# Graph attention over sorted edges with normalised node features, raw Bass

A Trainium2 kernel in raw Bass, and a series of changes to it. Each change is traced through the code, then its result is given.

Node features are centred by a matmul and squared and rectified on the scalar engine in 14 steps of 7 columns, while the gpsimd queue gathers chunks of the sorted destinations so that the vector engine can count node degrees; the projection follows, again in 14 steps. The main loop runs 248 blocks of 13 edges per partition: gathers fill four `slots`, the tensor engine forms edge logits in two PSUM banks, the vector engine scans running maxima and sums in the two halves of `V`, and the scalar engine writes the exponentials to PSUM and copies the state into `R` for storing. A tail joins nodes that span partitions, gathers each node's final state and adds the result to `x`. Five queues run independently; named semaphores order them across engines and DMAs, and drains order dependent instructions within an engine. Several buffers are reused under other names, such as `fill` in `eab`, `junk_a` and `junk_v` in `pen`, and the tail views in `V[:, 0]` and `R[:, 0]`.

## The inputs

The reference program's inputs, by name, type and shape:

~~~text
x: float32 [12500, 128]
src: int32 [412500]
dst: int32 [412500]
edge_attr_64: float32 [412500, 64]
L0_gnn_W_node: float32 [128, 128]
L0_gnn_W_edge: float32 [128, 64]
L0_gnn_a: float32 [4, 96]
~~~

## The kernel

This version passes the check below.

~~~python
import concourse.bass as bass
from concourse import mybir
from contextlib import ExitStack
P = 128
N = 12500
E = 412500
D = 128
H = 4
HD = 32
K = 64
W = 98
NP = P * W
T = 3224
KB = 13
BLOCKS = T // KB
PAIRS2 = BLOCKS // 2
SLOTS = 4
HB = HD + 1
VAL = H * HB
ROW = VAL + H
COL = KB + 1
CL = 512
CE = P * T // CL
SENTINEL = 16000
BIG = 2.0 ** 126
EPS = 1e-5
NG = 7
STEPS = W // NG
UN = 8
ITERS = BLOCKS // UN
RING = 8
PIECES = 8
PT = T // PIECES
def graph_attention_kernel(nc, x, x_t, src, dstf, dst16, lasts, ends, first, ea, w_node, w_node_t, a_blk, we2,
                           ident_c, centre_c, cols_c, out):
    fp32, bf16, i32, i16 = mybir.dt.float32, mybir.dt.bfloat16, mybir.dt.int32, mybir.dt.int16
    ALU = mybir.AluOpType
    ACT = mybir.ActivationFunctionType
    ds = bass.ds
    rows = nc.dram_tensor("rows_scratch", [NP, ROW], fp32).ap()
    tnode_d = nc.dram_tensor("tnode_scratch", [NP, H], fp32).ap()
    rest_d = nc.dram_tensor("rest_scratch", [NP, 1], fp32).ap()
    tdst_d = nc.dram_tensor("tdst_scratch", [P * T + NP, H], fp32).ap()
    state_d = nc.dram_tensor("state_scratch", [P * T + 1, ROW], fp32).ap()
    ctx = ExitStack()
    with ctx:
        def sb(name, shape, dt):
            return ctx.enter_context(nc.sbuf_tensor(name, shape, dt))
        def ps(name, cols):
            return ctx.enter_context(nc.psum_tensor(name, [P, cols], fp32))
        def sem(name):
            return ctx.enter_context(nc.semaphore(name))
        big = sb("big", [P, T * H], fp32)
        td = big[:, :].rearrange("p (t h) -> p t h", h=H)
        hT = big[:, 0:NP]
        xr = big[:, 0:NP].rearrange("p (w d) -> p w d", d=D)
        idx = sb("idx", [P, 2, SLOTS * KB], i32)
        slots = sb("slots", [P, SLOTS * KB, ROW], fp32)
        V = sb("V", [P, 2, ROW * COL], fp32)
        R = sb("R", [P, 2, KB, ROW], fp32)
        eab = sb("eab", [P, 2, KB * P], fp32)
        pen = sb("pen", [P, BLOCKS, H, COL], bf16)
        pen_a = sb("pen_a", [P, T], bf16)
        att = sb("att", [P, H * COL], fp32)
        z = sb("z", [P, H * KB], fp32)
        z2 = sb("z2", [P, H * KB], fp32)
        dm = sb("dm", [P, H * KB], fp32)
        D1 = sb("D1", [P, 2, H * KB], fp32)
        D2 = sb("D2", [P, 2, H * COL], fp32)
        w_att = sb("w_att", [P, 2 * H], fp32)
        w_ext = sb("w_ext", [P, D + 2 * H], fp32)
        w_raw = sb("w_raw", [P, D], fp32)
        we_raw = sb("we_raw", [P, 2 * K], fp32)
        a_sb = sb("a_sb", [P, 3 * H], fp32)
        ident = sb("ident", [P, P], fp32)
        centre = sb("centre", [P, P], fp32)
        cols = sb("cols", [P, W + 4], fp32)
        last_b = sb("last_b", [P, CL], fp32)
        half_n = sb("half_n", [P, W + 1], fp32)
        sgn = sb("sgn", [P, W + 1], fp32)
        chunk_i = sb("chunk_i", [P, W + 1], i32)
        within = sb("within", [P, W + 1], fp32)
        cnt = sb("cnt", [P, W + 1], fp32)
        deg = sb("deg", [P, W], fp32)
        none_f = sb("none_f", [P, W], fp32)
        pick = sb("pick", [P, W], fp32)
        put_i = sb("put_i", [P, W], i32)
        get_i = sb("get_i", [P, W], i32)
        rest = sb("rest", [P, W], fp32)
        tnode = sb("tnode", [P, W, H], fp32)
        rstd = sb("rstd", [P, W], fp32)
        var_s = sb("var_s", [P, W], fp32)
        minus_half = sb("minus_half", [P, W], fp32)
        ones = sb("ones", [P, 1], fp32)
        zero_row = sb("zero_row", [1, ROW], fp32)
        ends_s = sb("ends_s", [P, 4], fp32)
        first_i = sb("first_i", [P, 1], i32)
        t_first = sb("t_first", [P, H], fp32)
        x_first = sb("x_first", [P, D], fp32)
        rest_first = sb("rest_first", [P, 1], fp32)
        s_first = sb("s_first", [P, ROW], fp32)
        flag = sb("flag", [P, 8], fp32)
        fe_i = sb("fe_i", [P, 1], i32)
        fix_i = sb("fix_i", [P, 1], i32)
        assert UN % (2 * SLOTS) == 0 and BLOCKS % UN == 0 and T % PIECES == 0
        slot_flat = slots[:, :, :].rearrange("p a b -> p (a b)")
        sq = [slot_flat[:, k * NG * P:(k + 1) * NG * P] for k in range(2)]
        row_t = [slot_flat[:, 2 * NG * P + k * NG * ROW:2 * NG * P + (k + 1) * NG * ROW].rearrange("p (w r) -> p w r", r=ROW)
                 for k in range(2)]
        ring = V[:, :, :].rearrange("p a b -> p (a b)").bitcast(i16)[:, 0:RING * CE].rearrange("p (a b) -> p a b", b=CE)
        v_tail = V[:, 0, :]
        dst_s = R[:, :, :, :].rearrange("p a b c -> p (a b c)")[:, 0:T]
        fill = eab[:, :, :].rearrange("p a b -> p (a b)")[:, 0:T]
        junk = pen[:, :, :, :].rearrange("p a b c -> p (a b c)")
        junk_a = [junk[:, k * CL:(k + 1) * CL] for k in range(9)]
        junk_v = [junk[:, 9 * CL + k * CE:9 * CL + (k + 1) * CE] for k in range(RING)]
        junk_w = V[:, 1, :].bitcast(bf16)[:, 0:T]
        A = ps("A", 2048)
        ps_ae = [ps("ae0", 512), ps("ae1", 512)]
        ps_w = ps("wexp", 512)
        ps_x = ps("extra", 512)
        a_all = A[:, 0:VAL * COL]
        w_exp = [ps_w[:, 0:H * KB], ps_x[:, 0:H * KB]]
        var_p = [ps_x[:, 0:W // 2], ps_w[:, 0:W // 2]]
        centred = [A[:, k * 1024:k * 1024 + NG * P] for k in range(2)]
        WE = D + 2 * H
        proj = [(0, 3, ps_ae[0]), (3, 6, ps_ae[1]), (6, 7, ps_w)]
        loaded_x = [sem(f"loaded_x{k}") for k in range(STEPS)]
        loaded_w, loaded_ends, loaded_dst, loaded_lasts = (
            sem("loaded_w"), sem("loaded_ends"), sem("loaded_dst"), sem("loaded_lasts"))
        filled, tdst_filled, zeroed, zero_stored = sem("filled"), sem("tdst_filled"), sem("zeroed"), sem("zero_stored")
        half_done, w_done, w_copied, consts = sem("half_done"), sem("w_done"), sem("w_copied"), sem("consts")
        centre_done, squared, var_done, var_copied, rstd_done, projected, rows_ready = (
            sem("centre_done"), sem("squared"), sem("var_done"), sem("var_copied"), sem("rstd_done"),
            sem("projected"), sem("rows_ready"))
        rows_stored = [sem(f"rows_stored{k}") for k in range(2)]
        chunk_ready, chunk_dma, chunk_used = sem("chunk_ready"), [sem(f"chunk_dma{k}") for k in range(RING)], sem("chunk_used")
        put_ready, tnode_stored, scattered, rest_ready, rest_stored = (
            sem("put_ready"), sem("tnode_stored"), sem("scattered"), sem("rest_ready"), sem("rest_stored"))
        pen_a_done, pen_set, pen_done, first_dma, flags_done = (
            sem("pen_a_done"), sem("pen_set"), sem("pen_done"), sem("first_dma"), sem("flags_done"))
        td_dma = [sem(f"td_dma{k}") for k in range(PIECES)]
        idx_dma = [sem(f"idx_dma{k}") for k in range(2)]
        ea_dma = [sem(f"ea_dma{k}") for k in range(2)]
        gather_dma = [sem(f"gather_dma{k}") for k in range(SLOTS)]
        store_dma = [sem(f"store_dma{k}") for k in range(2)]
        ae_done, logits_done, d_ready, w_ready, a_ready, val_done, scanned, copied = (
            sem("ae_done"), sem("logits_done"), sem("d_ready"), sem("w_ready"), sem("a_ready"), sem("val_done"),
            sem("scanned"), sem("copied"))
        end_packed, end_t, mf_done, fac_done, sf_done, end_back, fix_gather, fix_max, fix_exp, fix_ready, fix_dma = (
            sem("end_packed"), sem("end_t"), sem("mf_done"), sem("fac_done"), sem("sf_done"), sem("end_back"),
            sem("fix_gather"), sem("fix_max"), sem("fix_exp"), sem("fix_ready"), sem("fix_dma"))
        get_dma = [sem(f"get_dma{k}") for k in range(STEPS)]
        slots_taken = sem("slots_taken")
        em_done, group_done, stored = sem("em_done"), sem("group_done"), sem("stored")
        x_again = [sem(f"x_again{k}") for k in range(STEPS // 2)]
        block = ctx.enter_context(nc.Block())
        def after(eng, s, v):
            if not (isinstance(v, int) and v <= 0):
                eng.wait_ge(s, v)
        def loop(eng, body):
            for q in range(UN):
                body(0, q)
            with eng.Fori(1, ITERS) as it:
                for q in range(UN):
                    body(it, q)
        EB = ITERS * UN
        hk = lambda a: a.rearrange("p (h t) -> p h t", h=H)
        vcols = lambda k: V[:, k, :].rearrange("p (c t) -> p c t", t=COL)
        mcols = lambda k: V[:, k, VAL * COL:ROW * COL]
        def tail_views():
            f = {}
            o = 0
            def take(n, parts=P):
                nonlocal o
                a = v_tail[0:parts, o:o + n]
                o += n
                return a
            f["pk"], f["pm"] = take(VAL), take(VAL)
            f["pw"], f["mk"] = take(P), take(P)
            f["mf"], f["e1"], f["e2"], f["sf"] = take(P + 1), take(P), take(P), take(P + 1)
            f["nm"] = take(P)
            assert o <= ROW * COL
            r0 = R[:, 0, :, :].rearrange("p a b -> p (a b)")
            q = 0
            def more(n, parts=P):
                nonlocal q
                a = r0[0:parts, q:q + n]
                q += n
                return a
            f["mf4"], f["g1"], f["g2"], f["sf4"] = more(P + 1, H), more(P, H), more(P, H), more(P + 1, H)
            f["cf"] = more(ROW)
            f["fx"] = more(3 * H)
            f["em"] = [more(NG * H).rearrange("p (w h) -> p w h", h=H) for _ in range(2)]
            f["tmp"] = more(VAL)
            f["den"] = more(H)
            f["dg"] = more(NG * H)
            assert q <= KB * ROW
            return f
        @block.sync
        def _(sp):
            sp.dma_start(last_b[:, :], lasts.broadcast_to([P, CL])).then_inc(loaded_lasts, 16)
            sp.dma_start(cols[:, :], cols_c).then_inc(loaded_lasts, 16)
            for a, b in ((w_raw, w_node), (we_raw, we2), (a_sb, a_blk), (centre, centre_c), (ident, ident_c)):
                sp.dma_start(a[:, :], b).then_inc(loaded_w, 16)
            sp.dma_start(w_ext[:, 0:D], w_node_t).then_inc(loaded_w, 16)
            for g in range(STEPS):
                sp.dma_start(hT[:, g * NG * P:(g + 1) * NG * P], x_t[:, g * NG * P:(g + 1) * NG * P]).then_inc(loaded_x[g], 16)
            sp.dma_start(dst_s, dstf).then_inc(loaded_dst, 16)
            sp.dma_start(ends_s[:, :], ends).then_inc(loaded_ends, 16)
            sp.dma_start(first_i[:, :], first).then_inc(loaded_ends, 16)
            sp.wait_ge(zeroed, 1)
            sp.dma_start(state_d[P * T:P * T + 1, :], zero_row[:, :]).then_inc(zero_stored, 16)
            sp.wait_ge(filled, 1)
            td_rows = tdst_d[0:P * T, :].rearrange("(p t) h -> p (t h)", p=P)
            for k in range(H):
                sp.dma_start(td_rows[:, k * T:(k + 1) * T], fill).then_inc(tdst_filled, 16)
            sp.dma_start(idx[:, 0, :], src[:, 0:SLOTS * KB]).then_inc(idx_dma[0], 16)
            for g in range(STEPS):
                sp.wait_ge(rows_ready, g + 1)
                sp.dma_start(rows.rearrange("(p w) r -> p w r", p=P)[:, g * NG:(g + 1) * NG, :], row_t[g % 2]).then_inc(rows_stored[g % 2], 16)
                if g == 6:
                    sp.wait_ge(tdst_filled, 64)
                    for d in range(2):
                        sp.dma_start(eab[:, d, :], ea[d * P:(d + 1) * P, :]).then_inc(ea_dma[d], 16)
            sp.dma_start(tnode_d.rearrange("(p w) h -> p (w h)", p=P), tnode[:, :, :].rearrange("p w h -> p (w h)")).then_inc(tnode_stored, 16)
            sp.wait_ge(rest_ready, 1)
            sp.dma_start(rest_d.rearrange("(p w) a -> p (w a)", p=P), rest[:, :]).then_inc(rest_stored, 16)
            sp.wait_ge(scattered, 16 * W)
            for k in range(PIECES):
                a, b = k * PT * H, (k + 1) * PT * H
                sp.dma_start(big[:, a:b], td_rows[:, a:b]).then_inc(td_dma[k], 16)
            state_rows = state_d[0:P * T, :].rearrange("(p t) r -> p (t r)", p=P)
            def store(b, k):
                sp.wait_ge(copied, b + 1)
                sp.dma_start(state_rows[:, ds(b * (KB * ROW), KB * ROW)], R[:, k, :, :].rearrange("p t r -> p (t r)")).then_inc(store_dma[k], 16)
            def body(it, q):
                i = it * UN + q
                if q % SLOTS == 0:
                    j = it * 2 + q // SLOTS
                    after(sp, gather_dma[SLOTS - 1], j * (16 * KB))
                    sp.dma_start(idx[:, 1 - q // SLOTS, :], src[:, ds(j * (SLOTS * KB) + SLOTS * KB, SLOTS * KB)]).then_inc(idx_dma[1 - q // SLOTS], 16)
                if q % 2 == 0:
                    d = it * (UN // 2) + q // 2
                    sp.wait_ge(ae_done, d + 1)
                    sp.dma_start(eab[:, q // 2 % 2, :], ea[ds(d * P + 2 * P, P), :]).then_inc(ea_dma[q // 2 % 2], 16)
                if not (isinstance(i, int) and i == 0):
                    store(i - 1, 1 - q % 2)
            loop(sp, body)
            store(EB - 1, 1)
            sp.wait_ge(d_ready, EB)
            for m in range(STEPS // 2):
                a, b = m * 2 * NG, (m + 1) * 2 * NG
                sp.dma_start(xr[:, a:b, :], x.rearrange("(p w) d -> p w d", p=P)[:, a:b, :]).then_inc(x_again[m], 16)
            o = out[0:NP, :].rearrange("(p w) d -> p w d", p=P)
            for g in range(STEPS):
                sp.wait_ge(group_done, g + 1)
                sp.dma_start(o[:, g * NG:(g + 1) * NG, :], xr[:, g * NG:(g + 1) * NG, :]).then_inc(stored, 16)
            sp.wait_ge(stored, 16 * STEPS)
            sp.wait_ge(fix_dma, 16)
        @block.gpsimd
        def _(pool):
            def gather(buf, table, index, done):
                pool.indirect_dma_start(buf, None, table, bass.IndirectOffsetOnAxis(ap=index, axis=0)).then_inc(done, 16)
            def scatter(table, index, buf, done):
                pool.indirect_dma_start(table, bass.IndirectOffsetOnAxis(ap=index, axis=0), buf, None).then_inc(done, 16)
            nc.gpsimd.memset(minus_half[:, :], -0.5)
            pool.drain()
            pool.wait_ge(loaded_lasts, 32)
            nc.gpsimd.tensor_tensor(half_n[:, :], cols[:, 0:W + 1], minus_half[:, 0:1].broadcast_to([P, W + 1]), ALU.add).then_inc(half_done, 1)
            def rstd_of(part):
                a, b = part * W // 2, (part + 1) * W // 2
                pool.wait_ge(var_copied, part + 1)
                nc.gpsimd.tensor_tensor(rstd[:, a:b], var_s[:, a:b], minus_half[:, a:b], ALU.pow).then_inc(rstd_done, 1)
            for k in range(W + 1):
                if k % 9 == 0:
                    pool.wait_ge(chunk_ready, k // 9 + 1)
                if k >= RING:
                    pool.wait_ge(chunk_used, k - RING + 1)
                gather(ring[:, k % RING, :], dst16[:, :], chunk_i[:, k:k + 1], chunk_dma[k % RING])
            rstd_of(0)
            rstd_of(1)
            pool.wait_ge(tdst_filled, 64)
            pool.wait_ge(put_ready, 1)
            for g in range(STEPS):
                pool.wait_ge(rows_ready, g + 1)
                for n in range(NG):
                    k = g * NG + n
                    scatter(tdst_d[:, :], put_i[:, k:k + 1], tnode[:, k, :], scattered)
            pool.wait_ge(loaded_ends, 32)
            pool.wait_ge(tnode_stored, 16)
            gather(t_first[:, :], tnode_d[:, :], first_i[:, 0:1], first_dma)
            for k in range(2):
                pool.wait_ge(rows_stored[k], 16 * (STEPS // 2))
            def body(it, q):
                s = q % SLOTS
                if s == 0:
                    pool.wait_ge(idx_dma[q // SLOTS], it * 16 + 16)
                after(pool, val_done, it * UN + q - SLOTS + 1)
                pool.sem_inc(slots_taken, 1)
                for j in range(KB):
                    gather(slots[:, s * KB + j, :], rows[:, :], idx[:, q // SLOTS, s * KB + j:s * KB + j + 1], gather_dma[s])
            loop(pool, body)
            pool.wait_ge(rest_stored, 16)
            gather(x_first[:, :], x[:, :], first_i[:, 0:1], first_dma)
            gather(rest_first[:, :], rest_d[:, :], first_i[:, 0:1], first_dma)
            pool.wait_ge(flags_done, 1)
            pool.wait_ge(zero_stored, 16)
            for k in range(2):
                pool.wait_ge(store_dma[k], 16 * (BLOCKS // 2))
            pool.wait_ge(val_done, BLOCKS)
            gather(s_first[:, :], state_d[:, :], fe_i[:, 0:1], fix_gather)
            for g in range(STEPS):
                if g >= 7:
                    pool.wait_ge(group_done, g - 6)
                for n in range(NG):
                    k = g * NG + n
                    gather(slots[:, k % 49, :], state_d[:, :], get_i[:, k:k + 1], get_dma[g])
            pool.wait_ge(fix_ready, 1)
            pool.wait_ge(stored, 16 * STEPS)
            scatter(out[:, :], fix_i[:, 0:1], x_first[:, :], fix_dma)
        @block.scalar
        def _(act):
            act.wait_ge(half_done, 1)
            act.wait_ge(loaded_lasts, 32)
            def count_chunks(m):
                for k in range(9 * m, 9 * m + 9):
                    nc.scalar.activation(junk_a[k % 9], last_b[:, :], ACT.Sign, bias=half_n[:, k:k + 1], scale=-1.0, accum_out=sgn[:, k:k + 1])
                act.drain()
                nc.scalar.activation(chunk_i[:, 9 * m:9 * m + 9], sgn[:, 9 * m:9 * m + 9], ACT.Copy, bias=CL / 2.0, scale=0.5).then_inc(chunk_ready, 1)
            def copy_weights():
                act.wait_ge(w_done, 1)
                act.wait_ge(consts, 1)
                nc.scalar.copy(w_ext[:, D:D + 2 * H], ps_x[:, 128:128 + 2 * H])
                nc.scalar.copy(w_att[0:K, 0:H], ps_x[0:K, 256:256 + H])
                nc.scalar.copy(w_att[K:2 * K, H:2 * H], ps_x[K:2 * K, 256:256 + H]).then_inc(w_copied, 1)
            def node_step(g):
                act.wait_ge(centre_done, g + 1)
                after(act, var_done, g - 1)
                nc.scalar.activation(sq[g % 2], centred[g % 2], ACT.Square)
                nc.scalar.activation(hT[:, g * NG * P:(g + 1) * NG * P], centred[g % 2], ACT.Relu).then_inc(squared, 1)
            count_chunks(0)
            copy_weights()
            for g in range(STEPS):
                node_step(g)
                if g < 10:
                    count_chunks(g + 1)
            act.wait_ge(pen_a_done, 1)
            act.wait_ge(pen_set, 1)
            for h in range(H):
                last = nc.scalar.activation(pen[:, :, h, 1:COL], pen_a[:, :].rearrange("p (b t) -> p b t", t=KB), ACT.Relu)
            last.then_inc(pen_done, 1)
            def body(it, q):
                i = it * UN + q
                v = q % 2
                act.wait_ge(d_ready, i + 1)
                after(act, val_done, i - 1)
                nc.scalar.activation(w_exp[v], D1[:, v, :], ACT.Exp).then_inc(w_ready, 1)
                after(act, scanned, i)
                nc.scalar.activation(a_all.rearrange("p (h v t) -> p h v t", h=H, v=HB),
                                     D2[:, v, :].rearrange("p (h a t) -> p h a t", h=H, a=1).broadcast_to([P, H, HB, COL]),
                                     ACT.Exp).then_inc(a_ready, 1)
                if not (isinstance(i, int) and i == 0):
                    copy_state(i - 1, 1 - v, it, q)
            def copy_state(b, k, it, q):
                if isinstance(b, int):
                    after(act, store_dma[k], 16 * (b // 2))
                else:
                    after(act, store_dma[k], it * (8 * UN) + 16 * ((q - 1) // 2))
                nc.scalar.copy(R[:, k, :, :], vcols(k)[:, :, 1:COL].rearrange("p c t -> p t c")).then_inc(copied, 1)
            loop(act, body)
            act.wait_ge(scanned, EB)
            copy_state(EB - 1, 1, 0, 0)
            act.wait_ge(mf_done, 1)
            f = tail_views()
            nc.scalar.activation(f["e1"], f["e1"], ACT.Exp)
            nc.scalar.activation(f["e2"], f["e2"], ACT.Exp)
            nc.scalar.activation(f["g1"], f["g1"], ACT.Exp)
            nc.scalar.activation(f["g2"], f["g2"], ACT.Exp).then_inc(fac_done, 1)
            act.wait_ge(fix_max, 1)
            nc.scalar.activation(f["fx"], f["fx"], ACT.Exp).then_inc(fix_exp, 1)
            for g in range(STEPS):
                act.wait_ge(get_dma[g], 16 * NG)
                after(act, group_done, g - 1)
                k = g * NG % 49
                nc.scalar.activation(f["em"][g % 2], slots[:, k:k + NG, VAL:ROW], ACT.Exp, scale=-1.0).then_inc(em_done, 1)
        @block.vector
        def _(dve):
            nc.vector.memset(fill, -BIG)
            nc.vector.memset(zero_row[:, :], 0.0)
            nc.vector.memset(ones[:, :], 1.0)
            nc.vector.memset(w_att[:, :], 0.0)
            nc.vector.memset(D2[:, :, :], -BIG)
            nc.vector.memset(att[:, :], 0.0)
            for k in range(2):
                nc.vector.memset(row_t[k], 1.0)
            dve.drain().then_inc(filled, 1)
            dve.sem_inc(zeroed, 1)
            dve.sem_inc(consts, 1)
            def count_within(k):
                dve.wait_ge(chunk_dma[k % RING], 16 * (k // RING + 1))
                nc.vector.tensor_scalar(junk_v[k % RING], ring[:, k % RING, :], cols[:, k:k + 1], None, ALU.is_lt, ALU.add,
                                        accum_out=within[:, k:k + 1]).then_inc(chunk_used, 1)
            def variance(part):
                a, b = part * W // 2, (part + 1) * W // 2
                dve.wait_ge(var_done, 7 * (part + 1))
                nc.vector.tensor_scalar(var_s[:, a:b], var_p[part], 1.0 / D, EPS, ALU.mult, ALU.add).then_inc(var_copied, 1)
            def project_copy(g):
                dve.wait_ge(projected, g + 1)
                dve.wait_ge(rstd_done, 1 if g < 7 else 2)
                after(dve, rows_stored[g % 2], 16 * (g // 2))
                for a, b, bank in proj:
                    v = bank[:, 0:(b - a) * WE].rearrange("p (w r) -> p w r", r=WE)
                    r = rstd[:, g * NG + a:g * NG + b]
                    nc.vector.tensor_tensor(
                        row_t[g % 2][:, a:b, 0:VAL].rearrange("p w (h v) -> p w h v", h=H)[:, :, :, 0:HD],
                        v[:, :, 0:D].rearrange("p w (h v) -> p w h v", h=H),
                        r.rearrange("p (w a b) -> p w a b", a=1, b=1).broadcast_to([P, b - a, H, HD]), ALU.mult)
                    rb = r.rearrange("p (w a) -> p w a", a=1).broadcast_to([P, b - a, H])
                    nc.vector.tensor_tensor(row_t[g % 2][:, a:b, VAL:ROW], v[:, :, D:D + H], rb, ALU.mult)
                    last = nc.vector.tensor_tensor(tnode[:, g * NG + a:g * NG + b, :], v[:, :, D + H:WE], rb, ALU.mult)
                last.then_inc(rows_ready, 1)
            dve.wait_ge(loaded_lasts, 32)
            for k in range(W + 1):
                if k % RING == 0:
                    dve.drain()
                count_within(k)
                if k == 60:
                    dve.wait_ge(loaded_dst, 16)
                    nc.vector.tensor_tensor(pen_a[:, 1:T], dst_s[:, 1:T], dst_s[:, 0:T - 1], ALU.is_equal)
                    nc.vector.memset(pen_a[:, 0:1], 0.0)
                    dve.drain()
                    nc.vector.tensor_scalar(pen_a[:, :], pen_a[:, :], 2.0 * BIG, -BIG, ALU.mult, ALU.add).then_inc(pen_a_done, 1)
                if k == 80:
                    variance(0)
            variance(1)
            dve.drain()
            nc.vector.tensor_copy(cnt[:, :], chunk_i[:, :])
            dve.drain()
            nc.vector.scalar_tensor_tensor(cnt[:, :], cnt[:, :], float(CE), within[:, :], ALU.mult, ALU.add)
            dve.drain()
            nc.vector.tensor_tensor(deg[:, :], cnt[:, 1:W + 1], cnt[:, 0:W], ALU.subtract)
            nc.vector.scalar_tensor_tensor(pick[:, :], cols[:, 0:W], float(P * T), cnt[:, 0:W], ALU.add, ALU.subtract)
            dve.drain()
            nc.vector.tensor_scalar(none_f[:, :], deg[:, :], 0.0, None, ALU.is_equal)
            nc.vector.tensor_scalar(rest[:, :], deg[:, :], -1.0, float(E), ALU.mult, ALU.add).then_inc(rest_ready, 1)
            dve.drain()
            nc.vector.tensor_tensor(pick[:, :], pick[:, :], none_f[:, :], ALU.mult)
            dve.drain()
            nc.vector.tensor_tensor(put_i[:, :], pick[:, :], cnt[:, 0:W], ALU.add).then_inc(put_ready, 1)
            dve.drain()
            nc.vector.tensor_scalar(pick[:, :], cnt[:, 1:W + 1], -1.0, float(P * T + 1), ALU.mult, ALU.add)
            dve.drain()
            nc.vector.tensor_tensor(pick[:, :], pick[:, :], none_f[:, :], ALU.mult)
            dve.drain()
            nc.vector.scalar_tensor_tensor(get_i[:, :], cnt[:, 1:W + 1], -1.0, pick[:, :], ALU.add, ALU.add)
            for g in range(STEPS):
                project_copy(g)
            nc.vector.memset(pen[:, :, :, 0:1], -BIG).then_inc(pen_set, 1)
            dve.wait_ge(loaded_ends, 32)
            nc.vector.tensor_scalar(junk_w, dst_s, ends_s[:, 1:2], None, ALU.is_equal, ALU.add, accum_out=flag[:, 4:5])
            nc.vector.tensor_tensor(flag[:, 0:1], ends_s[:, 0:1], ends_s[:, 1:2], ALU.is_equal)
            nc.vector.tensor_tensor(flag[:, 1:2], ends_s[:, 1:2], ends_s[:, 2:3], ALU.is_equal)
            nc.vector.tensor_tensor(flag[:, 2:3], ends_s[:, 2:3], ends_s[:, 3:4], ALU.is_equal)
            dve.drain()
            nc.vector.tensor_tensor(flag[:, 3:4], flag[:, 0:1], flag[:, 1:2], ALU.mult)
            nc.vector.tensor_tensor(flag[:, 5:6], flag[:, 1:2], flag[:, 2:3], ALU.mult)
            nc.vector.scalar_tensor_tensor(fe_i[:, :], flag[:, 4:5], -1.0, cols[:, W + 1:W + 2], ALU.add, ALU.add)
            dve.drain()
            nc.vector.tensor_scalar(flag[:, 5:6], flag[:, 5:6], -1.0, 1.0, ALU.mult, ALU.add)
            nc.vector.tensor_tensor(flag[:, 7:8], ends_s[:, 1:2], cols[:, W + 2:W + 3], ALU.subtract)
            dve.drain()
            nc.vector.tensor_tensor(flag[:, 6:7], flag[:, 0:1], flag[:, 5:6], ALU.mult)
            dve.drain()
            nc.vector.tensor_tensor(flag[:, 7:8], flag[:, 7:8], flag[:, 6:7], ALU.mult)
            dve.drain()
            nc.vector.tensor_tensor(fix_i[:, :], flag[:, 7:8], cols[:, W + 2:W + 3], ALU.add).then_inc(flags_done, 1)
            def targets(k):
                dve.wait_ge(td_dma[k], 16)
                a, b = k * PT, (k + 1) * PT
                if k == 0:
                    dve.wait_ge(first_dma, 16)
                    nc.vector.tensor_copy(td[:, 0, :], t_first[:, :])
                    dve.drain()
                for h in range(H):
                    nc.vector.tensor_tensor_scan(td[:, a:b, h], pen_a[:, a:b], td[:, a:b, h],
                                                 td[:, a - 1, h:h + 1] if k else -BIG, ALU.min, ALU.max)
            def logits(it, q):
                i = it * UN + q
                v = q % 2
                s = q % SLOTS
                dve.wait_ge(gather_dma[s], it * (32 * KB) + 16 * KB * (q // SLOTS + 1))
                nc.vector.tensor_tensor(hk(z[:, :]), slots[:, s * KB:(s + 1) * KB, VAL:ROW].rearrange("p t h -> p h t"),
                                        td[:, ds(i * KB, KB), :].rearrange("p t h -> p h t"), ALU.add)
                dve.drain()
                if v == 0:
                    dve.wait_ge(ae_done, it * (UN // 2) + q // 2 + 1)
                nc.vector.tensor_tensor(hk(z2[:, :]), hk(z[:, :]),
                                        ps_ae[q // 2 % 2][:, v * H * KB:(v + 1) * H * KB].rearrange("p (t h) -> p h t", h=H),
                                        ALU.add).then_inc(logits_done, 1)
                dve.drain()
                nc.vector.scalar_tensor_tensor(hk(att[:, :])[:, :, 1:COL], hk(z2[:, :]), 0.2, hk(z2[:, :]), ALU.mult, ALU.max)
                dve.drain()
                after(dve, copied, i - 1)
                nc.vector.tensor_tensor_scan(mcols(v), pen[:, ds(i, 1), :, :].rearrange("p a h t -> p (a h t)"), att[:, :], 0.0, ALU.min, ALU.max)
                dve.drain()
                after(dve, a_ready, i - 1)
                nc.vector.tensor_tensor(hk(D1[:, v, :]), hk(att[:, :])[:, :, 1:COL], hk(mcols(v))[:, :, 1:COL], ALU.subtract)
                nc.vector.tensor_tensor(hk(dm[:, :]), hk(mcols(v))[:, :, 0:KB], hk(mcols(v))[:, :, 1:COL], ALU.subtract)
                nc.vector.tensor_copy(hk(att[:, :])[:, :, 0:1], hk(mcols(v))[:, :, KB:COL])
                dve.drain()
                nc.vector.scalar_tensor_tensor(hk(D2[:, v, :])[:, :, 1:COL], pen[:, ds(i, 1), :, 1:COL].rearrange("p a h t -> p (a h) t"),
                                               -BIG, hk(dm[:, :]), ALU.add, ALU.add)
                dve.drain().then_inc(d_ready, 1)
            def sums(b, k, s, fresh):
                dve.wait_ge(w_ready, b + 1)
                v4 = vcols(k)[:, 0:VAL, :].rearrange("p (h v) t -> p h v t", h=H)
                nc.vector.tensor_tensor(v4[:, :, :, 1:COL],
                                        slots[:, s * KB:(s + 1) * KB, 0:VAL].rearrange("p t (h v) -> p h v t", h=H),
                                        w_exp[k].rearrange("p (h a t) -> p h a t", h=H, a=1).broadcast_to([P, H, HB, KB]),
                                        ALU.mult).then_inc(val_done, 1)
                if fresh:
                    nc.vector.memset(vcols(k)[:, 0:VAL, 0:1], 0.0)
                else:
                    nc.vector.tensor_copy(vcols(k)[:, 0:VAL, 0:1], vcols(1 - k)[:, 0:VAL, KB:COL])
                dve.drain()
                dve.wait_ge(a_ready, b + 1)
                nc.vector.tensor_tensor_scan(V[:, k, 0:VAL * COL], a_all, V[:, k, 0:VAL * COL], 0.0, ALU.mult, ALU.add).then_inc(scanned, 1)
            dve.wait_ge(pen_done, 1)
            targets(0)
            dve.drain()
            def body(it, q):
                first_block = isinstance(it, int) and q == 0
                logits(it, q)
                if isinstance(it, int) and q < PIECES - 1:
                    targets(q + 1)
                if not first_block:
                    sums(it * UN + q - 1, 1 - q % 2, (q - 1) % SLOTS, isinstance(it, int) and q == 1)
            loop(dve, body)
            dve.drain()
            sums(EB - 1, 1, SLOTS - 1, False)
            dve.drain()
            f = tail_views()
            endc = vcols(1)[:, :, KB:COL].rearrange("p c a -> p (c a)")
            hv = lambda a: a.rearrange("p (h v) -> p h v", h=H)
            wide = lambda a, n: a.rearrange("p (h b) -> p h b", b=1).broadcast_to([P, H, n])
            dve.wait_ge(copied, EB - 1)
            nc.vector.tensor_copy(hv(f["pk"][:, 0:D]), hv(endc[:, 0:VAL])[:, :, 0:HD])
            nc.vector.tensor_copy(f["pk"][:, D:VAL].rearrange("p (h b) -> p h b", b=1), hv(endc[:, 0:VAL])[:, :, HD:HB])
            nc.vector.tensor_copy(hv(f["pm"][:, 0:D]), wide(endc[:, VAL:ROW], HD))
            nc.vector.tensor_copy(f["pm"][:, D:VAL], endc[:, VAL:ROW])
            nc.vector.tensor_copy(f["pw"], flag[:, 3:4].broadcast_to([P, P]))
            dve.wait_ge(store_dma[0], 16 * (BLOCKS // 2))
            nc.vector.memset(f["mf"], 0.0)
            nc.vector.memset(f["mf4"], 0.0)
            nc.vector.memset(f["sf"], 0.0)
            nc.vector.memset(f["sf4"], 0.0)
            dve.drain().then_inc(end_packed, 1)
            dve.wait_ge(end_t, 1)
            pk_t, pm_t, mask_t = ps_ae[0][:, 0:P], ps_ae[0][:, P:2 * P], ps_ae[0][:, 2 * P:3 * P]
            pk4, pm4 = ps_ae[1][0:H, 0:P], ps_ae[1][0:H, P:2 * P]
            nc.vector.tensor_scalar(f["mk"], mask_t, BIG, None, ALU.mult)
            dve.drain()
            nc.vector.tensor_tensor_scan(f["mf"][:, 1:P + 1], f["mk"], pm_t, 0.0, ALU.min, ALU.max)
            nc.vector.tensor_tensor_scan(f["mf4"][:, 1:P + 1], f["mk"][0:H, :], pm4, 0.0, ALU.min, ALU.max)
            dve.drain()
            nc.vector.tensor_tensor(f["e1"], f["mf"][:, 0:P], f["mf"][:, 1:P + 1], ALU.subtract)
            nc.vector.tensor_tensor(f["e2"], pm_t, f["mf"][:, 1:P + 1], ALU.subtract)
            nc.vector.tensor_tensor(f["g1"], f["mf4"][:, 0:P], f["mf4"][:, 1:P + 1], ALU.subtract)
            nc.vector.tensor_tensor(f["g2"], pm4, f["mf4"][:, 1:P + 1], ALU.subtract)
            dve.drain()
            nc.vector.scalar_tensor_tensor(f["e1"], f["mk"], -BIG, f["e1"], ALU.add, ALU.add)
            nc.vector.scalar_tensor_tensor(f["g1"], f["mk"][0:H, :], -BIG, f["g1"], ALU.add, ALU.add)
            dve.drain().then_inc(mf_done, 1)
            dve.wait_ge(fac_done, 1)
            nc.vector.tensor_tensor(f["e2"], f["e2"], pk_t, ALU.mult)
            nc.vector.tensor_tensor(f["g2"], f["g2"], pk4, ALU.mult)
            dve.drain()
            nc.vector.tensor_tensor_scan(f["sf"][:, 1:P + 1], f["e1"], f["e2"], 0.0, ALU.mult, ALU.add)
            nc.vector.tensor_tensor_scan(f["sf4"][:, 1:P + 1], f["g1"], f["g2"], 0.0, ALU.mult, ALU.add)
            dve.drain().then_inc(sf_done, 1)
            dve.wait_ge(end_back, 1)
            cf = f["cf"]
            nc.vector.tensor_copy(hv(cf[:, 0:VAL])[:, :, 0:HD], hv(ps_x[:, 0:D]))
            nc.vector.tensor_copy(hv(cf[:, 0:VAL])[:, :, HD:HB], ps_x[:, D:VAL].rearrange("p (h b) -> p h b", b=1))
            nc.vector.tensor_copy(cf[:, VAL:ROW], ps_x[:, VAL:ROW])
            dve.wait_ge(fix_gather, 16)
            dve.drain()
            fx = f["fx"]
            nc.vector.tensor_tensor(f["den"], cf[:, VAL:ROW], s_first[:, VAL:ROW], ALU.max)
            dve.drain()
            nc.vector.tensor_tensor(fx[:, 0:H], cf[:, VAL:ROW], f["den"], ALU.subtract)
            nc.vector.tensor_tensor(fx[:, H:2 * H], s_first[:, VAL:ROW], f["den"], ALU.subtract)
            nc.vector.tensor_scalar(fx[:, 2 * H:3 * H], f["den"], -1.0, None, ALU.mult)
            dve.drain().then_inc(fix_max, 1)
            dve.wait_ge(fix_exp, 1)
            dve.wait_ge(first_dma, 48)
            nc.vector.tensor_tensor(hv(cf[:, 0:VAL]), hv(cf[:, 0:VAL]), wide(fx[:, 0:H], HB), ALU.mult)
            nc.vector.tensor_tensor(hv(f["tmp"]), hv(s_first[:, 0:VAL]), wide(fx[:, H:2 * H], HB), ALU.mult)
            nc.vector.tensor_scalar(f["den"], fx[:, 2 * H:3 * H], rest_first[:, 0:1], None, ALU.mult)
            dve.drain()
            nc.vector.tensor_tensor(cf[:, 0:VAL], cf[:, 0:VAL], f["tmp"], ALU.add)
            dve.drain()
            nc.vector.tensor_tensor(f["den"].rearrange("p (h b) -> p h b", b=1), f["den"].rearrange("p (h b) -> p h b", b=1),
                                    hv(cf[:, 0:VAL])[:, :, HD:HB], ALU.add)
            dve.drain()
            nc.vector.reciprocal(f["den"], f["den"])
            dve.drain()
            nc.vector.tensor_tensor(hv(cf[:, 0:VAL])[:, :, 0:HD], hv(cf[:, 0:VAL])[:, :, 0:HD], wide(f["den"], HD), ALU.mult)
            dve.drain()
            nc.vector.tensor_tensor(hv(x_first[:, :]), hv(x_first[:, :]), hv(cf[:, 0:VAL])[:, :, 0:HD], ALU.add).then_inc(fix_ready, 1)
            r_p = [ps_w[:, k * NG * H:(k + 1) * NG * H].rearrange("p (w h) -> p w h", h=H) for k in range(2)]
            dg = f["dg"].rearrange("p (w h) -> p w h", h=H)
            for g in range(STEPS):
                k = g * NG % 49
                rows_g = slots[:, k:k + NG, 0:VAL].rearrange("p w (h v) -> p w h v", h=H)
                dve.wait_ge(em_done, g + 1)
                nc.vector.tensor_tensor(dg, f["em"][g % 2], rest[:, g * NG:(g + 1) * NG].rearrange("p (w b) -> p w b", b=1).broadcast_to([P, NG, H]), ALU.mult)
                dve.drain()
                nc.vector.tensor_tensor(dg, dg, rows_g[:, :, :, HD], ALU.add)
                dve.drain()
                nc.vector.reciprocal(r_p[g % 2], dg)
                dve.drain()
                o = A[:, g % 2 * 1024:g % 2 * 1024 + NG * D].rearrange("p (w h v) -> p w h v", w=NG, h=H)
                nc.vector.tensor_tensor(o, rows_g[:, :, :, 0:HD],
                                        r_p[g % 2].rearrange("p w (h b) -> p w h b", b=1).broadcast_to([P, NG, H, HD]), ALU.mult)
                if g % 2 == 0:
                    dve.wait_ge(x_again[g // 2], 16)
                dve.drain()
                xg = xr[:, g * NG:(g + 1) * NG, :]
                nc.vector.tensor_tensor(xg, xg, A[:, g % 2 * 1024:g % 2 * 1024 + NG * D].rearrange("p (w d) -> p w d", d=D), ALU.add).then_inc(group_done, 1)
        @block.tensor
        def _(pe):
            mm = nc.tensor.matmul
            tp = nc.tensor.transpose
            pe.wait_ge(loaded_w, 96)
            mm(ps_x[:, 128:128 + 2 * H], w_raw[:, :], a_sb[:, 0:2 * H], start=True, stop=True)
            mm(ps_x[:, 256:256 + H], we_raw[:, :], a_sb[:, 2 * H:3 * H], start=True, stop=True).then_inc(w_done, 1)
            def centring(g):
                pe.wait_ge(loaded_x[g], 16)
                after(pe, squared, g - 1)
                for a, b in ((0, 512), (512, NG * P)):
                    last = mm(centred[g % 2][:, a:b], centre[:, :], hT[:, g * NG * P + a:g * NG * P + b], start=True, stop=True)
                last.then_inc(centre_done, 1)
            centring(0)
            pe.wait_ge(w_copied, 1)
            for g in range(STEPS):
                if g + 1 < STEPS:
                    centring(g + 1)
                pe.wait_ge(squared, g + 1)
                for n in range(NG):
                    last = mm(var_p[g // 7][:, g % 7 * NG + n:g % 7 * NG + n + 1], sq[g % 2][:, n * P:(n + 1) * P], ones[:, :], start=True, stop=True)
                last.then_inc(var_done, 1)
            pe.wait_ge(var_copied, 2)
            for g in range(STEPS):
                after(pe, rows_ready, g)
                for a, b, bank in proj:
                    for n in range(a, b):
                        last = mm(bank[:, (n - a) * WE:(n - a + 1) * WE], hT[:, (g * NG + n) * P:(g * NG + n + 1) * P], w_ext[:, :],
                                  start=True, stop=True)
                last.then_inc(projected, 1)
            pe.wait_ge(rows_ready, STEPS)
            def body(it, q):
                if q % 2 == 0:
                    k = q // 2 % 2
                    pe.wait_ge(ea_dma[k], it * 32 + 16 * (q // 4 + 1))
                    after(pe, logits_done, it * UN + q - 2)
                    for n in range(KB):
                        last = mm(ps_ae[k][:, n * 2 * H:(n + 1) * 2 * H], eab[:, k, n * P:(n + 1) * P], w_att[:, :], start=True, stop=True)
                    last.then_inc(ae_done, 1)
            loop(pe, body)
            f = tail_views()
            pe.wait_ge(end_packed, 1)
            tp(ps_ae[0][:, 0:P], f["pk"][:, 0:D], ident[:, :])
            tp(ps_ae[0][:, P:2 * P], f["pm"][:, 0:D], ident[:, :])
            mm(ps_ae[0][:, 2 * P:3 * P], f["pw"], ident[:, :], start=True, stop=True)
            tp(ps_ae[1][0:H, 0:P], f["pk"][:, D:VAL], ident[:, :])
            tp(ps_ae[1][0:H, P:2 * P], f["pm"][:, D:VAL], ident[:, :]).then_inc(end_t, 1)
            pe.wait_ge(sf_done, 1)
            tp(ps_x[:, 0:D], f["sf"][:, 0:P], ident[:, :])
            tp(ps_x[:, D:VAL], f["sf4"][:, 0:P], ident[0:H, 0:H])
            tp(ps_x[:, VAL:ROW], f["mf4"][:, 0:P], ident[0:H, 0:H]).then_inc(end_back, 1)
def kernel(**inputs):
    import numpy as _np
    import concourse.bacc as _bacc
    from concourse import mybir as _mybir
    from concourse.bass_utils import run_bass_kernel_spmd as _run
    x = _np.asarray(inputs["x"])
    src = _np.asarray(inputs["src"])
    dst = _np.asarray(inputs["dst"])
    ea = _np.asarray(inputs["edge_attr_64"])
    w_node = _np.asarray(inputs["L0_gnn_W_node"])
    w_edge = _np.asarray(inputs["L0_gnn_W_edge"])
    att = _np.asarray(inputs["L0_gnn_a"])
    f4 = _np.float32
    xp = _np.zeros((NP, D), f4)
    xp[:N] = x
    xt = xp.reshape(P, W, D).transpose(2, 1, 0).reshape(D, NP)
    srcp = _np.zeros(P * T, _np.int32)
    srcp[:E] = src
    dstp = _np.full(P * T, SENTINEL, _np.int32)
    dstp[:E] = dst
    dst2 = dstp.reshape(P, T)
    dst512 = dstp.reshape(CL, CE)
    ends = _np.full((P, 4), -1.0, f4)
    ends[1:, 0] = dst2[:-1, -1]
    ends[:, 1] = dst2[:, 0]
    ends[:, 2] = dst2[:, -1]
    ends[:-1, 3] = dst2[1:, 0]
    eap = _np.zeros((P * T, K), f4)
    eap[:E] = ea
    eat = eap.reshape(P, PAIRS2, KB, 2, K).transpose(1, 3, 4, 2, 0).reshape(PAIRS2 * P, KB * P)
    eat = _np.concatenate([eat, _np.zeros((2 * P, KB * P), f4)])
    a_blk = _np.zeros((P, 3 * H), f4)
    for h in range(H):
        for k in range(3):
            a_blk[h * HD:(h + 1) * HD, k * H + h] = att[h, k * HD:(k + 1) * HD]
    cols = _np.zeros((P, W + 4), f4)
    cols[:, :W + 1] = _np.arange(P)[:, None] * W + _np.arange(W + 1)[None, :]
    cols[:, W + 1] = _np.arange(P) * T
    cols[:, W + 2] = NP + _np.arange(P)
    given = {
        "x": xp, "x_t": xt, "src": _np.concatenate([srcp.reshape(P, T), _np.zeros((P, SLOTS * KB), _np.int32)], axis=1), "dstf": dst2.astype(f4), "dst16": dst512.astype(_np.int16),
        "lasts": dst512[:, -1].astype(f4).reshape(1, CL), "ends": ends, "first": dst2[:, 0:1], "ea": eat,
        "w_node": w_node, "w_node_t": w_node.T, "a_blk": a_blk, "we2": _np.concatenate([w_edge, w_edge], axis=1),
        "ident": _np.eye(P, dtype=f4), "centre": (_np.eye(P) - 1.0 / P).astype(f4), "cols": cols,
    }
    nc = _bacc.Bacc("TRN2", target_bir_lowering=False, num_devices=1)
    arrays, args = {}, []
    for name, a in given.items():
        a = _np.ascontiguousarray(a)
        arrays[f"in_{name}_dram"] = a
        args.append(nc.dram_tensor(f"in_{name}_dram", a.shape, _mybir.dt.from_np(a.dtype), kind="ExternalInput").ap())
    args.append(nc.dram_tensor("out_0_dram", (NP + P, D), _mybir.dt.float32, kind="ExternalOutput").ap())
    graph_attention_kernel(nc, *args)
    r = _run(nc, [arrays], core_ids=[0])
    return r.results[0]["out_0_dram"][:N]
~~~

## The check

Each version is built for the chip and then run in the instruction-level simulator with its race detector on. The run must end, and the outputs must be finite and agree with the reference within bounds. A version can fail by a data race (a PSUM bank conflict among them), a semaphore race, a deadlock, NaN or inf, wrong values, a read of memory that it has not written, or a refusal by the build. The simulator fills memory that was never written with NaN and refuses most reads of bytes that still belong to an earlier tile.

## Change 1, to the kernel above

~~~diff
--- before.py
+++ after.py
@@ -112,16 +112,16 @@
         dst_s = R[:, :, :, :].rearrange("p a b c -> p (a b c)")[:, 0:T]
         fill = eab[:, :, :].rearrange("p a b -> p (a b)")[:, 0:T]
         junk = pen[:, :, :, :].rearrange("p a b c -> p (a b c)")
-        junk_a = [junk[:, k * CL:(k + 1) * CL] for k in range(9)]
-        junk_v = [junk[:, 9 * CL + k * CE:9 * CL + (k + 1) * CE] for k in range(RING)]
-        junk_w = V[:, 1, :].bitcast(bf16)[:, 0:T]
+        junk_a = junk[:, 0:CL]
+        junk_v = junk[:, CL:CL + CE]
+        junk_w = junk[:, 4 * CL:4 * CL + T]
         A = ps("A", 2048)
         ps_ae = [ps("ae0", 512), ps("ae1", 512)]
         ps_w = ps("wexp", 512)
         ps_x = ps("extra", 512)
         a_all = A[:, 0:VAL * COL]
-        w_exp = [ps_w[:, 0:H * KB], ps_x[:, 0:H * KB]]
-        var_p = [ps_x[:, 0:W // 2], ps_w[:, 0:W // 2]]
+        w_exp = [ps_w[:, k * H * KB:(k + 1) * H * KB] for k in range(2)]
+        var_p = ps_x[:, 0:W]
         centred = [A[:, k * 1024:k * 1024 + NG * P] for k in range(2)]
         WE = D + 2 * H
         proj = [(0, 3, ps_ae[0]), (3, 6, ps_ae[1]), (6, 7, ps_w)]
@@ -265,7 +265,6 @@
             def scatter(table, index, buf, done):
                 pool.indirect_dma_start(table, bass.IndirectOffsetOnAxis(ap=index, axis=0), buf, None).then_inc(done, 16)
             nc.gpsimd.memset(minus_half[:, :], -0.5)
-            pool.drain()
             pool.wait_ge(loaded_lasts, 32)
             nc.gpsimd.tensor_tensor(half_n[:, :], cols[:, 0:W + 1], minus_half[:, 0:1].broadcast_to([P, W + 1]), ALU.add).then_inc(half_done, 1)
             def rstd_of(part):
@@ -325,7 +324,7 @@
             act.wait_ge(loaded_lasts, 32)
             def count_chunks(m):
                 for k in range(9 * m, 9 * m + 9):
-                    nc.scalar.activation(junk_a[k % 9], last_b[:, :], ACT.Sign, bias=half_n[:, k:k + 1], scale=-1.0, accum_out=sgn[:, k:k + 1])
+                    nc.scalar.activation(junk_a, last_b[:, :], ACT.Sign, bias=half_n[:, k:k + 1], scale=-1.0, accum_out=sgn[:, k:k + 1])
                 act.drain()
                 nc.scalar.activation(chunk_i[:, 9 * m:9 * m + 9], sgn[:, 9 * m:9 * m + 9], ACT.Copy, bias=CL / 2.0, scale=0.5).then_inc(chunk_ready, 1)
             def copy_weights():
@@ -399,12 +398,12 @@
             dve.sem_inc(consts, 1)
             def count_within(k):
                 dve.wait_ge(chunk_dma[k % RING], 16 * (k // RING + 1))
-                nc.vector.tensor_scalar(junk_v[k % RING], ring[:, k % RING, :], cols[:, k:k + 1], None, ALU.is_lt, ALU.add,
+                nc.vector.tensor_scalar(junk_v, ring[:, k % RING, :], cols[:, k:k + 1], None, ALU.is_lt, ALU.add,
                                         accum_out=within[:, k:k + 1]).then_inc(chunk_used, 1)
             def variance(part):
                 a, b = part * W // 2, (part + 1) * W // 2
                 dve.wait_ge(var_done, 7 * (part + 1))
-                nc.vector.tensor_scalar(var_s[:, a:b], var_p[part], 1.0 / D, EPS, ALU.mult, ALU.add).then_inc(var_copied, 1)
+                nc.vector.tensor_scalar(var_s[:, a:b], var_p[:, a:b], 1.0 / D, EPS, ALU.mult, ALU.add).then_inc(var_copied, 1)
             def project_copy(g):
                 dve.wait_ge(projected, g + 1)
                 dve.wait_ge(rstd_done, 1 if g < 7 else 2)
@@ -422,8 +421,6 @@
                 last.then_inc(rows_ready, 1)
             dve.wait_ge(loaded_lasts, 32)
             for k in range(W + 1):
-                if k % RING == 0:
-                    dve.drain()
                 count_within(k)
                 if k == 60:
                     dve.wait_ge(loaded_dst, 16)
@@ -448,7 +445,6 @@
             nc.vector.tensor_tensor(pick[:, :], pick[:, :], none_f[:, :], ALU.mult)
             dve.drain()
             nc.vector.tensor_tensor(put_i[:, :], pick[:, :], cnt[:, 0:W], ALU.add).then_inc(put_ready, 1)
-            dve.drain()
             nc.vector.tensor_scalar(pick[:, :], cnt[:, 1:W + 1], -1.0, float(P * T + 1), ALU.mult, ALU.add)
             dve.drain()
             nc.vector.tensor_tensor(pick[:, :], pick[:, :], none_f[:, :], ALU.mult)
@@ -537,19 +533,18 @@
                 if not first_block:
                     sums(it * UN + q - 1, 1 - q % 2, (q - 1) % SLOTS, isinstance(it, int) and q == 1)
             loop(dve, body)
-            dve.drain()
             sums(EB - 1, 1, SLOTS - 1, False)
             dve.drain()
             f = tail_views()
             endc = vcols(1)[:, :, KB:COL].rearrange("p c a -> p (c a)")
             hv = lambda a: a.rearrange("p (h v) -> p h v", h=H)
             wide = lambda a, n: a.rearrange("p (h b) -> p h b", b=1).broadcast_to([P, H, n])
-            dve.wait_ge(copied, EB - 1)
             nc.vector.tensor_copy(hv(f["pk"][:, 0:D]), hv(endc[:, 0:VAL])[:, :, 0:HD])
             nc.vector.tensor_copy(f["pk"][:, D:VAL].rearrange("p (h b) -> p h b", b=1), hv(endc[:, 0:VAL])[:, :, HD:HB])
             nc.vector.tensor_copy(hv(f["pm"][:, 0:D]), wide(endc[:, VAL:ROW], HD))
             nc.vector.tensor_copy(f["pm"][:, D:VAL], endc[:, VAL:ROW])
             nc.vector.tensor_copy(f["pw"], flag[:, 3:4].broadcast_to([P, P]))
+            dve.wait_ge(copied, EB)
             dve.wait_ge(store_dma[0], 16 * (BLOCKS // 2))
             nc.vector.memset(f["mf"], 0.0)
             nc.vector.memset(f["mf4"], 0.0)
@@ -649,9 +644,8 @@
                     centring(g + 1)
                 pe.wait_ge(squared, g + 1)
                 for n in range(NG):
-                    last = mm(var_p[g // 7][:, g % 7 * NG + n:g % 7 * NG + n + 1], sq[g % 2][:, n * P:(n + 1) * P], ones[:, :], start=True, stop=True)
+                    last = mm(var_p[:, g * NG + n:g * NG + n + 1], sq[g % 2][:, n * P:(n + 1) * P], ones[:, :], start=True, stop=True)
                 last.then_inc(var_done, 1)
-            pe.wait_ge(var_copied, 2)
             for g in range(STEPS):
                 after(pe, rows_ready, g)
                 for a, b, bank in proj:
~~~

The change collapses the junk_a, junk_v, w_exp and var_p areas, moves junk_w into pen, drops several drains and the wait on var_copied in the tensor block, and replaces the wait for copied at EB - 1 with a later one at EB. Two things are to be checked: whether junk_w shares no live bytes with pen, and whether copy_state has finished reading V[:, 0] before f["pk"] is written.

`junk_w = junk[:, 4 * CL:4 * CL + T]` covers elements 2048 to 5271 of pen, and its `tensor_scalar` follows `nc.vector.memset(pen[:, :, :, 0:1], -BIG)`. It overwrites 230 of the -BIG cells, and the scalar block's Relu into pen may run from pen_set on, so live bytes are shared. For `f["pk"]`, the vector block has waited for copied at 246 and a_ready at 248. `copy_state` of block 246, which reads V[:, 0], stands behind the Exp that raises a_ready to 248, so that read is unordered too.

Both lie far into the program; a third place comes first. In the gpsimd block, `nc.gpsimd.memset(minus_half[:, :], -0.5)` is followed by `pool.wait_ge(loaded_lasts, 32)`, which counts two loads of the sync block, and then by the `tensor_tensor` that reads `minus_half[:, 0:1]`. The Trainium skill's GPSIMD page says completion gates only what waits on it, and nothing now waits on the memset. The counting, the chunk gathers and `count_within` all sit behind half_done, which this unordered read raises. It is a data race on minus_half.

Verdict: it fails with a data race.

Result: the version failed with a data race.

~~~text
RaceCondition: Single-core race (core 0)
READ(minus_half) without proper synchronization with prior op WRITE(minus_half) which is Pool instruction #5, but this READ is only synchronized with Pool instructions through #4.
Prior Instruction I-342 :  PL Memset out=[dt.float32@minus_half_set:[[98, 128], [1, 98]]] mode=Const constant=3204448256 
Current Instruction I-344 :  PL TensorTensor wait:S[loaded_lasts]>=32 out=[dt.float32@half_n_set:[[99, 128], [1, 99]]] in=[dt.float32@cols_set:[[102, 128], [1, 99]], dt.float32@minus_half_set:[[98, 128], [0, 99]]] op=AluOpType.add  update:S[half_done]++1
~~~

## Change 2, to the kernel above

~~~diff
--- before.py
+++ after.py
@@ -89,6 +89,7 @@
         rest = sb("rest", [P, W], fp32)
         tnode = sb("tnode", [P, W, H], fp32)
         rstd = sb("rstd", [P, W], fp32)
+        std = sb("std", [P, W], fp32)
         var_s = sb("var_s", [P, W], fp32)
         minus_half = sb("minus_half", [P, W], fp32)
         ones = sb("ones", [P, 1], fp32)
@@ -130,8 +131,8 @@
             sem("loaded_w"), sem("loaded_ends"), sem("loaded_dst"), sem("loaded_lasts"))
         filled, tdst_filled, zeroed, zero_stored = sem("filled"), sem("tdst_filled"), sem("zeroed"), sem("zero_stored")
         half_done, w_done, w_copied, consts = sem("half_done"), sem("w_done"), sem("w_copied"), sem("consts")
-        centre_done, squared, var_done, var_copied, rstd_done, projected, rows_ready = (
-            sem("centre_done"), sem("squared"), sem("var_done"), sem("var_copied"), sem("rstd_done"),
+        centre_done, squared, var_done, var_copied, std_done, projected, rows_ready = (
+            sem("centre_done"), sem("squared"), sem("var_done"), sem("var_copied"), sem("std_done"),
             sem("projected"), sem("rows_ready"))
         rows_stored = [sem(f"rows_stored{k}") for k in range(2)]
         chunk_ready, chunk_dma, chunk_used = sem("chunk_ready"), [sem(f"chunk_dma{k}") for k in range(RING)], sem("chunk_used")
@@ -268,18 +269,12 @@
             pool.drain()
             pool.wait_ge(loaded_lasts, 32)
             nc.gpsimd.tensor_tensor(half_n[:, :], cols[:, 0:W + 1], minus_half[:, 0:1].broadcast_to([P, W + 1]), ALU.add).then_inc(half_done, 1)
-            def rstd_of(part):
-                a, b = part * W // 2, (part + 1) * W // 2
-                pool.wait_ge(var_copied, part + 1)
-                nc.gpsimd.tensor_tensor(rstd[:, a:b], var_s[:, a:b], minus_half[:, a:b], ALU.pow).then_inc(rstd_done, 1)
             for k in range(W + 1):
                 if k % 9 == 0:
                     pool.wait_ge(chunk_ready, k // 9 + 1)
                 if k >= RING:
                     pool.wait_ge(chunk_used, k - RING + 1)
                 gather(ring[:, k % RING, :], dst16[:, :], chunk_i[:, k:k + 1], chunk_dma[k % RING])
-            rstd_of(0)
-            rstd_of(1)
             pool.wait_ge(tdst_filled, 64)
             pool.wait_ge(put_ready, 1)
             for g in range(STEPS):
@@ -339,12 +334,18 @@
                 after(act, var_done, g - 1)
                 nc.scalar.activation(sq[g % 2], centred[g % 2], ACT.Square)
                 nc.scalar.activation(hT[:, g * NG * P:(g + 1) * NG * P], centred[g % 2], ACT.Relu).then_inc(squared, 1)
+            def deviation(part):
+                a, b = part * W // 2, (part + 1) * W // 2
+                act.wait_ge(var_copied, part + 1)
+                nc.scalar.activation(std[:, a:b], var_s[:, a:b], ACT.Sqrt).then_inc(std_done, 1)
             count_chunks(0)
             copy_weights()
             for g in range(STEPS):
                 node_step(g)
                 if g < 10:
                     count_chunks(g + 1)
+            deviation(0)
+            deviation(1)
             act.wait_ge(pen_a_done, 1)
             act.wait_ge(pen_set, 1)
             for h in range(H):
@@ -407,7 +408,6 @@
                 nc.vector.tensor_scalar(var_s[:, a:b], var_p[part], 1.0 / D, EPS, ALU.mult, ALU.add).then_inc(var_copied, 1)
             def project_copy(g):
                 dve.wait_ge(projected, g + 1)
-                dve.wait_ge(rstd_done, 1 if g < 7 else 2)
                 after(dve, rows_stored[g % 2], 16 * (g // 2))
                 for a, b, bank in proj:
                     v = bank[:, 0:(b - a) * WE].rearrange("p (w r) -> p w r", r=WE)
@@ -433,7 +433,8 @@
                     nc.vector.tensor_scalar(pen_a[:, :], pen_a[:, :], 2.0 * BIG, -BIG, ALU.mult, ALU.add).then_inc(pen_a_done, 1)
                 if k == 80:
                     variance(0)
-            variance(1)
+                if k == 93:
+                    variance(1)
             dve.drain()
             nc.vector.tensor_copy(cnt[:, :], chunk_i[:, :])
             dve.drain()
@@ -454,6 +455,17 @@
             nc.vector.tensor_tensor(pick[:, :], pick[:, :], none_f[:, :], ALU.mult)
             dve.drain()
             nc.vector.scalar_tensor_tensor(get_i[:, :], cnt[:, 1:W + 1], -1.0, pick[:, :], ALU.add, ALU.add)
+            dve.wait_ge(std_done, 2)
+            nc.vector.reciprocal(rstd[:, :], std[:, :])
+            dve.drain()
+            nc.vector.tensor_tensor(std[:, :], rstd[:, :], rstd[:, :], ALU.mult)
+            dve.drain()
+            nc.vector.tensor_tensor(std[:, :], std[:, :], var_s[:, :], ALU.mult)
+            dve.drain()
+            nc.vector.tensor_scalar(std[:, :], std[:, :], -0.5, 1.5, ALU.mult, ALU.add)
+            dve.drain()
+            nc.vector.tensor_tensor(rstd[:, :], rstd[:, :], std[:, :], ALU.mult)
+            dve.drain()
             for g in range(STEPS):
                 project_copy(g)
             nc.vector.memset(pen[:, :, :, 0:1], -BIG).then_inc(pen_set, 1)
~~~

The change replaces the pow in rstd_of by a Sqrt in deviation, followed by a reciprocal and a correction step in the vector block, and moves variance(1) to k == 93. Two things are to be checked: whether variance(1) at its new place can always be reached by var_done without a circular wait, and whether rstd is complete and accurate before project_copy reads it.

The sync block issues all 14 loads of hT before its first wait. `centring(g)` needs `loaded_x[g]` and squared at g - 1; `node_step(g)` needs centre_done at g + 1 and var_done at g - 1; `count_chunks` waits for nothing. From the vector block this chain takes only consts, raised after the opening memsets. To arrive at k == 93, the vector block needs gather 93, hence chunk_ready at 11, which `count_chunks(10)` raises at g = 9, ahead of both `deviation` calls. So var_done reaches 14 while `variance(1)` waits, and no circle forms.

`deviation(0)` and `deviation(1)` wait for var_copied at 1 and 2, write columns 0 to 48 and 49 to 97 of std, and raise std_done to 2. `dve.wait_ge(std_done, 2)` precedes the reciprocal, and a drain follows each of the five instructions, the last one ahead of `project_copy(0)`. They form rstd * (1.5 - 0.5 * var_s * rstd * rstd), a Newton step that roughly squares the relative error. The Trainium skill's ScalarE page measures Sqrt at no more than 58 ULP over [1, 2), so rstd is complete and accurate.

Verdict: it passes the check.

Result: the version passed the check.

## Change 3, to the kernel above

~~~diff
--- before.py
+++ after.py
@@ -407,7 +407,6 @@
                 nc.vector.tensor_scalar(var_s[:, a:b], var_p[part], 1.0 / D, EPS, ALU.mult, ALU.add).then_inc(var_copied, 1)
             def project_copy(g):
                 dve.wait_ge(projected, g + 1)
-                dve.wait_ge(rstd_done, 1 if g < 7 else 2)
                 after(dve, rows_stored[g % 2], 16 * (g // 2))
                 for a, b, bank in proj:
                     v = bank[:, 0:(b - a) * WE].rearrange("p (w r) -> p w r", r=WE)
~~~

The change removes the wait on rstd_done from project_copy, so that projected and rows_stored are the waits left at its head. Two things are to be checked: whether rstd_of has written the columns of rstd that project_copy multiplies by before they are read, and whether the chain from var_copied through projected orders the gpsimd block's work before the vector block's.

`rstd_of` is the only writer of rstd. It runs on the gpsimd queue behind all 99 chunk gathers and raises rstd_done, which no line waits for any more. `project_copy(0)` takes `r = rstd[:, g * NG + a:g * NG + b]`, starting with columns 0 to 2. At its head stand projected at 1 and `after(dve, rows_stored[g % 2], 16 * (g // 2))`, whose value is 0 for g = 0 and which therefore emits no wait. The last thing the vector block awaited from the gpsimd queue is chunk_dma of gather 98, issued ahead of `rstd_of`. Nothing on the vector queue holds the read behind the pow.

var_copied forks. The tensor block takes `pe.wait_ge(var_copied, 2)`, projects, and raises projected; the gpsimd block takes `pool.wait_ge(var_copied, part + 1)` and computes the pow. In its projection loop the tensor block waits only for rows_ready, a vector count, so projected says nothing about the gpsimd branch.

The two branches run side by side, and the multiply can reach rstd while the pow has not stored it. Those columns are then memory that was never written.

Verdict: it reads memory that it has not written, or goes out of bounds.

Result: the version read memory that it had not written, or went out of bounds.

~~~text
RuntimeError: Attempt to read data for sbuf tensor rstd (id: 41) accessed memory that's uninitialized
~~~

## Change 4, to the kernel above

~~~diff
--- before.py
+++ after.py
@@ -550,6 +550,7 @@
             nc.vector.tensor_copy(hv(f["pm"][:, 0:D]), wide(endc[:, VAL:ROW], HD))
             nc.vector.tensor_copy(f["pm"][:, D:VAL], endc[:, VAL:ROW])
             nc.vector.tensor_copy(f["pw"], flag[:, 3:4].broadcast_to([P, P]))
+            dve.wait_ge(copied, EB)
             dve.wait_ge(store_dma[0], 16 * (BLOCKS // 2))
             nc.vector.memset(f["mf"], 0.0)
             nc.vector.memset(f["mf4"], 0.0)
~~~

The change adds a wait for copied to reach EB in the vector block, after the copy into f["pw"] and before the wait on store_dma[0]. Two things are to be checked: whether copied reaches exactly EB without needing anything the vector block does later, and whether the final copy_state can get the store_dma[1] count it waits for.

EB is 31 * 8 = 248. The scalar loop calls `copy_state(i - 1, 1 - v, it, q)` for i from 1 to 247, which raises copied to 247, and `copy_state(EB - 1, 1, 0, 0)` adds the last one. That call stands behind `act.wait_ge(scanned, EB)`. The 248th scanned comes from `sums(EB - 1, 1, SLOTS - 1, False)`, which the vector block issues ahead of the new wait. So copied reaches exactly 248 without anything the vector block issues later.

For b = 247, `after(act, store_dma[k], 16 * (b // 2))` asks store_dma[1] for 16 * 123 = 1968. The odd blocks 1 to 245 are 123 stores. The last of them, block 245, is issued by the sync loop at i = 246 and needs copied at 246, raised inside the scalar loop. The sync loop's other waits there, ae_done and gather_dma, rest on logits_done and val_done counts that the vector loop has already given.

The store_dma[0] wait that follows needs 124 even stores; the last, block 246, needs copied at 247. The added wait is always satisfied, and it only tightens the order.

Verdict: it passes the check.

Result: the version passed the check.

## Change 5, on top of change 4

~~~diff
--- before.py
+++ after.py
@@ -544,7 +544,6 @@
             endc = vcols(1)[:, :, KB:COL].rearrange("p c a -> p (c a)")
             hv = lambda a: a.rearrange("p (h v) -> p h v", h=H)
             wide = lambda a, n: a.rearrange("p (h b) -> p h b", b=1).broadcast_to([P, H, n])
-            dve.wait_ge(copied, EB - 1)
             nc.vector.tensor_copy(hv(f["pk"][:, 0:D]), hv(endc[:, 0:VAL])[:, :, 0:HD])
             nc.vector.tensor_copy(f["pk"][:, D:VAL].rearrange("p (h b) -> p h b", b=1), hv(endc[:, 0:VAL])[:, :, HD:HB])
             nc.vector.tensor_copy(hv(f["pm"][:, 0:D]), wide(endc[:, VAL:ROW], HD))
~~~

The change removes the wait for copied at EB - 1 ahead of the copies into f["pk"], f["pm"] and f["pw"], leaving the later wait at EB. Two things are to be checked: whether copy_state for block EB - 2 has finished reading V[:, 0] before those copies write v_tail, and whether the remaining waits protect the memsets of f["mf"], f["mf4"], f["sf"] and f["sf4"].

v_tail is V[:, 0], and `f["pk"]`, `f["pm"]` and `f["pw"]` take its elements 0 to 391. Block 246, which is EB - 2, keeps its state in that half. The scalar block copies it in its body for i = 247, in this order: the Exp that raises w_ready to 248, the Exp that raises a_ready to 248, then `copy_state` with b = 246 and k = 0, which reads `vcols(k)[:, :, 1:COL]` and raises copied to 247.

Before the copies, the vector block has waited in `logits` for copied at i - 1 = 246, which covers blocks 0 to 245, and in `sums(EB - 1, 1, SLOTS - 1, False)` for w_ready and a_ready at 248. Both of those are raised ahead of the copy of block 246. So the first write of `f["pk"]` can overtake that read: a data race on V.

`dve.wait_ge(copied, EB)` covers the copies of blocks 246 and 247, and store_dma[0] at 16 * 124 covers every store out of R[:, 0]. The memsets of `f["mf"]`, `f["sf"]`, `f["mf4"]` and `f["sf4"]` are protected, but they come after the five copies.

Verdict: it fails with a data race.

Result: the version failed with a data race.

~~~text
RaceCondition: Single-core race (core 0)
WRITE(V) without proper synchronization with prior op READ(V) which is Activation instruction #888, but this WRITE is only synchronized with Activation instructions through #887.
Prior Instruction I-2399 : ACT TensorCopy wait:S[store_dma0]>=R[Activation_tmp_2396] out=[dt.float32@R_set:[[3536, 128], [1, 1768]]] in=[dt.float32@V_set+1:[[3808, 128], [1, 13], [14, 136]]]  update:S[copied]++1
Current Instruction I-3511 : DVE TensorCopy out=[dt.float32@V_set:[[3808, 128], [1, 128]]] in=[dt.float32@V_set+1917:[[3808, 128], [462, 4], [14, 32]]] 
~~~
